# A change to a kernel

A Trainium2 kernel in Tile for eight cores. Each change is traced through the code before it is run; then its result is given, and at the end why.

## The inputs

From the reference program:

~~~python
kernel_name = 'mk_macaron_d1_jaxref_r4_ecf8da'
~~~

The reference program's inputs, by name, type and shape, before any split over the cores:

~~~text
L0_attn_x: bfloat16 [2, 1024, 512]
L0_attn_w_q: bfloat16 [512, 512]
L0_attn_w_k: bfloat16 [512, 512]
L0_attn_w_v: bfloat16 [512, 512]
L0_attn_w_o: bfloat16 [512, 512]
L0_ffn_weight: bfloat16 [512, 512]
L0_ffn_bias: bfloat16 [512]
L0_ffn_ln_gamma: bfloat16 [512]
L0_ffn_ln_beta: bfloat16 [512]
~~~

## The kernel

This version passes the check below.

~~~python
import numpy as np
import ml_dtypes
import concourse.bass as bass
import concourse.tile as tile
from concourse import mybir
from concourse.libnrt import ArmIdentity
from concourse.kernels.custom_comms.operand import get_peer_info
BF = mybir.dt.bfloat16
F32 = mybir.dt.float32
I16 = mybir.dt.int16
I32 = mybir.dt.int32
AF = mybir.ActivationFunctionType
AL = mybir.AluOpType
AX = mybir.AxisListType
ET = mybir.EngineType
SHIFT = 35.0
L_LO = 1e-25
L_HI = 1e33
LN_EPS = 1e-5
EPS_LL = 1e-10 / (1.0 + 1e-5)
HALF_LL = 0.5 * (1.0 + 1e-5) ** -0.5
SLOT = (0, 2, 1, 3)
SCALE = float(1.0 / np.sqrt(32.0))
def input_shard_spec():
    heads = (("core_b", "hbm"), None)
    return {
        "L0_attn_x": ("core_a", None, None),
        "L0_attn_w_q": heads,
        "L0_attn_w_k": heads,
        "L0_attn_w_v": heads,
    }
def _constants():
    ident = np.eye(128, dtype=np.float32)
    rot = np.zeros((128, 128), np.float32)
    for p in range(128):
        if p % 32 < 16:
            rot[p + 16, p] = -1.0
        else:
            rot[p - 16, p] = 1.0
    t = np.arange(1024, dtype=np.float32)
    inv = (1.0 / 10000.0 ** (np.arange(0, 32, 2, dtype=np.float32) / np.float32(32))).astype(np.float32)
    fr = np.outer(t, inv)
    emb = np.concatenate([fr, fr], -1)
    cos = np.tile(np.cos(emb).T, (4, 1))
    sin = np.tile(np.sin(emb).T, (4, 1))
    bf = ml_dtypes.bfloat16
    return (
        np.concatenate([ident, rot], 1).astype(bf),
        np.concatenate([cos, sin], 1).astype(np.float32),
    )
_BY = {}
for _k in range(128):
    _a = ArmIdentity(_k, n=128)
    _BY[_a.logical] = _a
def _peer(arm, r):
    dst = _BY[arm.logical - arm.logical % 8 + r].pa
    return get_peer_info(arm.pa, dst)
def kernel(tc, ins, outs):
    nc = tc.nc
    ident_np, trig_np = _constants()
    cst_d = nc.inline_tensor(ident_np, name="cst_tab")
    trig_d = nc.inline_tensor(trig_np, name="trig_tab")
    x_d = ins["L0_attn_x"][0]
    out_d = outs[0]
    with (
        tc.sbuf_pool(name="cpool", bufs=1) as cp,
        tc.sbuf_pool(name="wpool", bufs=1) as wp,
        tc.sbuf_pool(name="stat", bufs=4) as sp,
        tc.sbuf_pool(name="work", bufs=3) as wk,
        tc.sbuf_pool(name="probs", bufs=4) as pb,
        tc.psum_pool(name="psum", bufs=2) as pp,
    ):
        gat = [cp.tile([128, 4, 4, 128], BF, name="gat0"), cp.tile([128, 2, 4, 4, 64], BF, name="gat1")]
        PW = [128, 64, 64]
        crecv = [cp.tile([128, 4, PW[p]], BF, name=f"crecv{p}") for p in range(3)]
        yrecv = [cp.tile([PW[p], 8, 512], BF, name=f"yrecv{p}") for p in range(3)]
        frecv = cp.tile([1, 8, 16], F32, name="frecv")
        crecv_x = cp.tile([128, 4, 256], BF, name="crecv_x")
        yrecv_x = cp.tile([128, 8, 2, 512], BF, name="yrecv_x")
        pid = nc.sync.partition_id()
        with tc.collective(
            replica_groups=[list(range(8))],
            shared_outs=[b[:] for b in (*gat, *crecv, *yrecv, frecv, crecv_x, yrecv_x)],
            sems=17,
        ) as cc:
            g_sem, c_sem, y_sem = cc.sems[0:2], cc.sems[2:5], (cc.sems[5:7], cc.sems[7:9], cc.sems[9:11])
            f_sem, cx_sem, yx_sem, g2_sem, g3_sem = cc.sems[11], cc.sems[12], cc.sems[13:15], cc.sems[15], cc.sems[16]
            def group_send(jobs, with_flag=False):
                total, ftotal = {}, set()
                for arm in tc.SwitchCoreId([ET.Pool], n=128):
                    me = arm.logical % 8
                    g, j = me // 4 * 4, me % 4
                    order = (j ^ 2, j ^ 3, j ^ 1, j) if SLOT[j] < 2 else (j ^ 1, j, j ^ 2, j ^ 3)
                    for k, (dst_of, src_of, recvs) in enumerate(jobs):
                        for r in order:
                            info = _peer(arm, g + r)
                            sem = next(sem for sem, senders, _ in recvs if j in senders)
                            cc.remote_dma(
                                dst_of(j), src_of(r), remote_sem=sem,
                                pid=info.peer_pid, routing_id=info.peer_routing_id,
                                dma_engine_mask=info.peer_dma_mask,
                            )
                        for q, (_, senders, _) in enumerate(recvs):
                            inc = sum(
                                bin(_peer(_BY[arm.logical - me + g + x], me).peer_dma_mask).count("1") for x in senders
                            )
                            total.setdefault((k, q), set()).add(inc)
                    if with_flag:
                        finc = 0
                        for r in range(8):
                            info = _peer(arm, r)
                            cc.remote_dma(
                                frecv[:, me, :], flag[:], remote_sem=f_sem, pid=info.peer_pid,
                                routing_id=info.peer_routing_id, dma_engine_mask=info.peer_dma_mask,
                            )
                            finc += bin(_peer(_BY[arm.logical - me + r], me).peer_dma_mask).count("1")
                        ftotal.add(finc)
                for k, (_, _, recvs) in enumerate(jobs):
                    for q, (sem, _, bufs) in enumerate(recvs):
                        assert len(total[k, q]) == 1, total
                        cc.wait_inc(sem, total[k, q].pop(), acquire=bufs, expected_ns=2200)
                if with_flag:
                    assert len(ftotal) == 1, ftotal
                    cc.wait_inc(f_sem, ftotal.pop(), acquire=[frecv[:]], expected_ns=2200)
            region = tc.manual_schedule(engines={ET.PE, ET.Activation, ET.DVE})
            region.__enter__()
            wf = wp.tile([128, 4, 512], BF, name="wf")
            wv_ = ins["L0_ffn_weight"].rearrange("(o p) f -> p o f", p=128)
            cst = cp.tile([128, 256], BF, name="cst")
            nc.scalar.dma_start(out=wf[:, 0:2, :], in_=wv_[:, 0:2, :])
            nc.scalar.dma_start(out=wf[:, 2:4, :], in_=wv_[:, 2:4, :])
            nc.scalar.dma_start(out=cst[:], in_=cst_d[:, :])
            nc.scalar.preload_act_table_set("natural_log_exp_and_others")
            xs = cp.tile([128, 2, 512], BF, name="xs")
            j = pid % 4
            nc.sync.dma_start(out=xs[:, 0, :], in_=x_d[bass.ds((j % 2) * 256 + (j // 2) * 128, 128), :])
            nc.sync.dma_start(out=xs[0:64, 1, :], in_=x_d[bass.ds(j * 64 + 512, 64), :])
            nc.sync.dma_start(out=xs[64:128, 1, :], in_=x_d[bass.ds(j * 64 + 768, 64), :])
            gb = cp.tile([8, 128], BF, name="gb")
            nc.sync.dma_start(out=gb[0:4, :], in_=ins["L0_ffn_ln_gamma"].rearrange("(a p) -> a p", p=128))
            nc.sync.dma_start(out=gb[4:8, :], in_=ins["L0_ffn_ln_beta"].rearrange("(a p) -> a p", p=128))
            brow0 = cp.tile([1, 512], BF, name="brow0")
            nc.sync.dma_start(out=brow0[:], in_=ins["L0_ffn_bias"].rearrange("(a p) -> a p", a=1))
            wqkv = wp.tile([128, 3, 512], BF, name="wqkv")
            for i, n in enumerate(("L0_attn_w_k", "L0_attn_w_q", "L0_attn_w_v")):
                nc.sync.dma_start(out=wqkv[:, i, :], in_=ins[n][:, :])
            trig = cp.tile([128, 2, 1024], F32, name="trig")
            tv = trig_d[:, :].rearrange("p (a t) -> p a t", a=2)
            wo = wp.tile([128, 4, 512], BF, name="wo")
            nc.sync.dma_start(out=trig[:, :, 0:512], in_=tv[:, :, 0:512])
            nc.sync.dma_start(out=wo[:], in_=ins["L0_attn_w_o"].rearrange("(o p) f -> p o f", p=128))
            nc.sync.dma_start(out=trig[:, :, 512:1024], in_=tv[:, :, 512:1024])
            ident = cst[:, 0:128]
            rot = cst[:, 128:256]
            ones_f = cp.tile([128, 128], F32, name="ones_f")
            nc.vector.memset(ones_f[:], 1.0)
            ones_b = cp.tile([128, 128], BF, name="ones_b")
            nc.vector.memset(ones_b[:], 1.0)
            warm = cp.tile([128, 512], BF, name="warm_rhs")
            nc.vector.memset(warm[:], 0.0)
            eps_ll = cp.tile([128, 1], F32, name="eps_ll")
            nc.vector.memset(eps_ll[:], EPS_LL)
            eps_ln = cp.tile([128, 1], F32, name="eps_ln")
            nc.vector.memset(eps_ln[:], LN_EPS)
            nshift = cp.tile([128, 1], F32, name="nshift")
            nc.vector.memset(nshift[:], -SHIFT)
            mrow = cp.tile([128, 2, 128], BF, name="mrow")
            nc.gpsimd.memset(mrow[:], 0.0)
            nc.gpsimd.memset(mrow[:, 0, 64:128], 1.0)
            nc.gpsimd.memset(mrow[:, 1, 0:64], -1.0e30)
            vaug = cp.tile([128, 8, 4, 33], BF, name="vaug")
            nc.gpsimd.memset(vaug[:, :, :, 32:33], 1.0)
            def moments(src):
                n = src.shape[0]
                st = sp.tile([n, 6], F32, name="st", tag=f"st{n}")
                mv = sp.tile([n, 2], F32, name="mv", tag=f"mv{n}")
                nc.vector.bn_stats(st[:], src)
                nc.vector.bn_aggr(mv[:], st[:])
                return mv
            def rstd(mv, eps):
                n = mv.shape[0]
                rs = sp.tile([n, 1], F32, name="rs", tag=f"rs{n}")
                lnv = sp.tile([n, 1], F32, name="lnv", tag=f"lnv{n}")
                nc.scalar.activation(lnv[:], mv[:, 1:2], AF.Ln, bias=eps[0:n])
                nc.scalar.activation(rs[:], lnv[:], AF.Exp, scale=-0.5)
                return rs
            def ln_stats(src, eps):
                mv = moments(src)
                return mv, rstd(mv, eps)
            def dummy(n, where=None):
                if where is None:
                    where = pp.tile([128, 512], F32, name="warm", tag="big")[:]
                for _ in range(n):
                    nc.tensor.matmul(where, ones_b[:], warm[:], start=True, stop=True)
            def normed(src, mv, rs, tag):
                n = src.shape[0]
                xn = wk.tile([n, 512], BF, name="xn", tag=f"{tag}{n}", bufs=2)
                nc.vector.tensor_scalar(
                    out=xn[:], in0=src, scalar1=mv[:, 0:1], scalar2=rs[:], op0=AL.subtract, op1=AL.mult
                )
                return xn
            def transposed(xn, tag="m"):
                n = xn.shape[0]
                ps = pp.tile([128, 4, n], BF, name="t_ps", tag=tag)
                for ft in range(4):
                    nc.tensor.transpose(ps[:, ft, :], xn[:, ft * 128 : ft * 128 + 128], ident[0:n, 0:n])
                return ps
            def parts(xn, split, tag="m"):
                n = xn.shape[0]
                out = []
                for a, b in ((0, split), (split, 4)):
                    ps = pp.tile([128, b - a, n], BF, name="t_ps", tag=tag)
                    for ft in range(a, b):
                        nc.tensor.transpose(ps[:, ft - a, :], xn[:, ft * 128 : ft * 128 + 128], ident[0:n, 0:n])
                    out.append(ps)
                return out
            def normed_parts(src, mv, rs, split, tag):
                n = src.shape[0]
                xn = wk.tile([n, 512], BF, name="xn", tag=f"{tag}{n}", bufs=2)
                for c in (slice(0, 128 * split), slice(128 * split, 512)):
                    nc.vector.tensor_scalar(
                        out=xn[:, c], in0=src[:, c], scalar1=mv[:, 0:1], scalar2=rs[:], op0=AL.subtract, op1=AL.mult
                    )
                return xn
            brow = cp.tile([1, 512], BF, name="brow")
            nc.gpsimd.tensor_scalar(out=brow[:], in0=brow0[:], scalar1=0.5, scalar2=None, op0=AL.mult)
            asum = cp.tile([128, 3], F32, name="asum")
            junk = [wk.tile([128, 1024], BF, name=f"junk{i}", tag=f"junk{i}", bufs=1) for i in range(2)]
            wt_ps = []
            def w_transposes(os_):
                for o in os_:
                    for ft in range(4):
                        nc.tensor.transpose(
                            wt_ps[ft // 2][:, ft % 2, o * 128 : o * 128 + 128],
                            wf[:, o, ft * 128 : ft * 128 + 128], ident,
                        )
            def xt_evac(xt_ps):
                xt = wk.tile([128, 4, 128], BF, name="xt", tag="xt", bufs=2)
                for ft in range(4):
                    nc.scalar.activation(
                        xt[:, ft, :], xt_ps[:, ft, :], AF.Identity, scale=gcol[:, ft : ft + 1],
                        bias=gcol[:, 4 + ft : 5 + ft],
                    )
                return xt
            def ffn1(t, xt):
                for ft in range(4):
                    nc.tensor.matmul(ys[t][:], xt[:, ft, :], wt[:, ft, :], start=False, stop=(ft == 3))
            wti = wp.tile([128, 4, 512], I16, name="wti")
            wt = wp.tile([128, 4, 512], BF, name="wt")
            wT = wp.tile([128, 3, 4, 128], BF, name="wT")
            wR = wp.tile([128, 2, 4, 128], BF, name="wR")
            x1 = cp.tile([128, 2, 512], BF, name="x1")
            xn2t = [cp.tile([128, 4, 128], BF, name="xn2t0"), cp.tile([128, 2, 4, 64], BF, name="xn2t1")]
            g_job = [
                (lambda s: gat[0][:, SLOT[s]], lambda r: xn2t[0][:],
                 [(g_sem[0], (0, 2), [gat[0][:, 0:2]]), (g2_sem, (1, 3), [gat[0][:, 2:4]])]),
                (lambda s: gat[1][:, 0, s], lambda r: xn2t[1][:, 0], [(g_sem[1], range(4), [gat[1][:, 0]])]),
                (lambda s: gat[1][:, 1, s], lambda r: xn2t[1][:, 1], [(g3_sem, range(4), [gat[1][:, 1]])]),
            ]
            def rotated(i):
                src = wT[:, i].rearrange("p f (h a k) -> p (f h) a k", a=2, k=16)
                dst = wR[:, i].rearrange("p f (h a k) -> p (f h) a k", a=2, k=16)
                nc.vector.tensor_scalar(
                    out=dst[:, :, 0, :], in0=src[:, :, 1, :], scalar1=-1.0, scalar2=None, op0=AL.mult
                )
                nc.vector.tensor_copy(dst[:, :, 1, :], src[:, :, 0, :])
            ys = [pp.tile([128, 512], F32, name="y", tag="o") for _ in range(2)]
            spare = ys[1][:]
            dummy(7, spare)
            wt_ps += [pp.tile([128, 2, 512], BF, name="wt_ps", tag="big") for _ in range(2)]
            nc.scalar.activation(
                junk[0][:], wf[:, 0:2, :].rearrange("p a f -> p (a f)"), AF.Abs, accum_out=asum[:, 0:1]
            )
            nc.scalar.activation(junk[1][:, 0:512], wf[:, 2, :], AF.Abs, accum_out=asum[:, 1:2])
            nc.vector.tensor_reduce(
                out=asum[:, 2:3], in_=wf[:, 3, :], axis=AX.X, op=AL.add, apply_absolute_value=True
            )
            w_transposes((0, 1))
            mv0, rs0 = ln_stats(xs[:, 0, :], eps_ll)
            tot = pp.tile([128, 4], F32, name="tot", tag="m")
            nc.tensor.matmul(tot[:, 0:3], ones_f[:], asum[:], start=True, stop=True)
            w_transposes((2, 3))
            winv = cp.tile([128, 3], F32, name="winv")
            nc.vector.tensor_reduce(out=winv[:, 2:3], in_=tot[:, 0:3], axis=AX.X, op=AL.add)
            nc.vector.tensor_scalar(
                out=winv[:, 0:1], in0=winv[:, 2:3], scalar1=float(1.0 / (512 * 512)), scalar2=1e-5,
                op0=AL.mult, op1=AL.add,
            )
            nc.vector.reciprocal(winv[:, 1:2], winv[:, 0:1])
            gb_ps = pp.tile([128, 8], BF, name="gb_ps", tag="m")
            nc.tensor.transpose(gb_ps[:], gb[:], cst[0:8, 0:8])
            nc.tensor.matmul(ys[0][:], ident, xs[:, 0, :], start=True, stop=False)
            gcol = cp.tile([128, 8], F32, name="gcol")
            nc.vector.tensor_scalar(out=gcol[:, 0:4], in0=gb_ps[:, 0:4], scalar1=HALF_LL, scalar2=None, op0=AL.mult)
            nc.vector.tensor_scalar(out=gcol[:, 4:8], in0=gb_ps[:, 4:8], scalar1=0.5, scalar2=None, op0=AL.mult)
            for ft in range(2, 4):
                nc.scalar.activation(wti[:, ft, :], wt_ps[1][:, ft % 2, :], AF.Copy, scale=winv[:, 1:2])
            xn = normed(xs[:, 0, :], mv0, rs0, "xn")
            for ft in range(2):
                nc.vector.tensor_scalar(
                    out=wti[:, ft, :], in0=wt_ps[0][:, ft, :], scalar1=winv[:, 1:2], scalar2=None, op0=AL.mult,
                )
            dummy(1, spare)
            xt_ps = parts(xn, 2)
            dummy(4, spare)
            nc.tensor.matmul(ys[0][:], ones_b[0:1, :], brow[:], start=False, stop=False)
            def clip(ft):
                nc.vector.tensor_scalar(
                    out=wt[:, ft, :], in0=wti[:, ft, :], scalar1=-1.0, scalar2=1.0, op0=AL.max, op1=AL.min
                )
            xt = wk.tile([128, 4, 128], BF, name="xt", tag="xt", bufs=2)
            for ft in range(2):
                nc.scalar.activation(
                    xt[:, ft, :], xt_ps[0][:, ft, :], AF.Identity, scale=gcol[:, ft : ft + 1],
                    bias=gcol[:, 4 + ft : 5 + ft],
                )
            clip(0)
            clip(1)
            for ft in range(2, 4):
                nc.vector.tensor_scalar(
                    out=xt[:, ft, :], in0=xt_ps[1][:, ft - 2, :], scalar1=gcol[:, ft : ft + 1],
                    scalar2=gcol[:, 4 + ft : 5 + ft], op0=AL.mult, op1=AL.add,
                )
            clip(2)
            clip(3)
            dummy(1, spare)
            for ft in range(4):
                nc.tensor.matmul(ys[0][:], xt[:, ft, :], wt[:, ft, :], start=False, stop=(ft == 3))
            w_ps = pp.tile([128, 4, 4, 128], BF, name="w_ps", tag="big")
            for i in range(3):
                for ft in range(4):
                    nc.tensor.transpose(w_ps[:, i, ft, :], wqkv[:, i, ft * 128 : ft * 128 + 128], ident)
            woT = wp.tile([128, 4, 512], BF, name="woT")
            woC = wp.tile([128, 4, 512], BF, name="woC")
            x1C = cp.tile([128, 512], BF, name="x1C")
            wtg = wp.tile([128, 4, 512], BF, name="wtg")
            bcol = cp.tile([128, 4, 128], BF, name="bcol")
            nc.gpsimd.tensor_copy(
                bcol[:], gcol[:, 4:8].rearrange("p (a b) -> p a b", b=1).to_broadcast([128, 4, 128])
            )
            zb = cp.tile([128, 512], F32, name="zb")
            def prep_wo(half):
                w_ps = pp.tile([128, 2, 512], BF, name="wo_ps", tag="m")
                for o in range(4):
                    for f in range(2):
                        ft = 2 * half + f
                        nc.tensor.transpose(
                            w_ps[:, f, o * 128 : o * 128 + 128], wo[:, o, ft * 128 : ft * 128 + 128], ident
                        )
                return half, w_ps
            def evac_wo(state):
                half, w_ps = state
                nc.vector.tensor_copy(woT[:, 2 * half : 2 * half + 2, :], w_ps[:])
            def mean_wo():
                cm_ps = pp.tile([128, 4], F32, name="cm_ps", tag="m")
                for ft in range(4):
                    for o in range(4):
                        nc.tensor.matmul(
                            cm_ps[:, ft : ft + 1], wo[:, o, ft * 128 : ft * 128 + 128], ones_b[:, 0:1],
                            start=(o == 0), stop=(o == 3),
                        )
                cm = sp.tile([128, 4], F32, name="cm")
                nc.vector.tensor_scalar(out=cm[:], in0=cm_ps[:], scalar1=1.0 / 512, scalar2=None, op0=AL.mult)
                return cm
            mv1 = moments(xs[:, 1, :])
            rs1 = rstd(mv1, eps_ll)
            mv2 = moments(ys[0][:])
            xn = normed(xs[:, 1, :], mv1, rs1, "xn")
            nc.scalar.copy(wT[:, 0], w_ps[:, 0])
            rs2 = rstd(mv2, eps_ln)
            xn2 = normed_parts(ys[0][:], mv2, rs2, 3, "xn2")
            xt_ps = transposed(xn, "big")
            xt = wk.tile([128, 4, 128], BF, name="xt", tag="xt", bufs=2)
            def xt_part(fts):
                for ft in fts:
                    nc.scalar.activation(
                        xt[:, ft, :], xt_ps[:, ft, :], AF.Identity, scale=gcol[:, ft : ft + 1],
                        bias=gcol[:, 4 + ft : 5 + ft],
                    )
            xt_part((0, 1))
            dummy(2, spare)
            xt2_ps = parts(xn2, 3)
            nc.scalar.copy(xn2t[0][:, 0:3, :], xt2_ps[0][:])
            xt_part((2, 3))
            nc.vector.tensor_copy(xn2t[0][:, 3:4, :], xt2_ps[1][:])
            group_send(g_job[0:1])
            nc.tensor.matmul(ys[1][:], ident, xs[:, 1, :], start=True, stop=False)
            nc.tensor.matmul(ys[1][:], ones_b[0:1, :], brow[:], start=False, stop=False)
            w0 = prep_wo(0)
            ffn1(1, xt)
            nc.vector.tensor_copy(wT[:, 1], w_ps[:, 1])
            rotated(0)
            nc.scalar.copy(wT[:, 2], w_ps[:, 2])
            nc.scalar.copy(x1[:, 0, :], ys[0][:])
            def centre_wo(cm):
                for ft in range(4):
                    nc.vector.tensor_scalar(
                        out=woC[:, ft, :], in0=woT[:, ft, :], scalar1=cm[:, ft : ft + 1], scalar2=None,
                        op0=AL.subtract,
                    )
            def centre_x1():
                mv = moments(x1[:, 1, :])
                nc.vector.tensor_scalar(
                    out=x1C[:], in0=x1[:, 1, :], scalar1=mv[:, 0:1], scalar2=None, op0=AL.subtract
                )
            def prep_weight():
                for ft in range(4):
                    nc.vector.tensor_scalar(
                        out=wtg[:, ft, :], in0=wt[:, ft, :], scalar1=gcol[:, ft : ft + 1], scalar2=None, op0=AL.mult
                    )
            def prep_bias(z_ps, fts):
                if z_ps is None:
                    z_ps = pp.tile([128, 512], F32, name="z_ps", tag="m")
                    nc.tensor.matmul(z_ps[:], ones_b[0:1, :], brow[:], start=True, stop=False)
                for ft in fts:
                    nc.tensor.matmul(z_ps[:], bcol[:, ft, :], wt[:, ft, :], start=False, stop=(ft == 3))
                if 3 in fts:
                    nc.vector.tensor_copy(zb[:], z_ps[:])
                return z_ps
            rotated(1)
            evac_wo(w0)
            mv3 = moments(ys[1][:])
            rs3 = rstd(mv3, eps_ln)
            nmr = sp.tile([128, 1], F32, name="nmr")
            nc.vector.tensor_scalar(
                out=nmr[:], in0=mv3[:, 0:1], scalar1=rs3[:], scalar2=-1.0, op0=AL.mult, op1=AL.mult
            )
            xn2b = wk.tile([128, 512], BF, name="xn", tag="xn2128", bufs=2)
            nc.scalar.activation(xn2b[:], ys[1][:], AF.Identity, scale=rs3[:], bias=nmr[:])
            def send_tile1():
                xt2_ps = transposed(xn2b, "o")
                for k in range(2):
                    nc.scalar.copy(xn2t[1][:, k], xt2_ps[:, :, 64 * k : 64 * k + 64])
                nc.scalar.copy(x1[:, 1, :], ys[1][:])
                group_send(g_job[1:3])
            qk = [cp.tile([128, 1024], BF, name="kT"), cp.tile([128, 1024], BF, name="qT")]
            kT, qT = qk
            pend = {}
            def proj(which, g):
                ps = pp.tile([128, 2, 256], F32, name="pj", tag="m" if g else "big")
                for a, w in enumerate((wT,) if g else (wT, wR)):
                    for ft in range(4):
                        if g < 2:
                            tok = gat[0][:, 2 * g : 2 * g + 2, ft, :]
                        else:
                            tok = gat[1][:, g - 2, :, ft, :]
                        nc.tensor.matmul(ps[:, a, :], w[:, which, ft, :], tok, start=(ft == 0), stop=(ft == 3))
                if g:
                    sb = wk.tile([128, 256], BF, name="pj_sb", tag="pj_sb")
                    if g == 1:
                        nc.scalar.copy(sb[:], ps[:, 0, :])
                    else:
                        nc.vector.tensor_copy(sb[:], ps[:, 0, :])
                    pend[which, g] = (ps, sb)
                else:
                    pend[which, g] = (ps, None)
            def rope(which, g):
                ps, sb = pend.pop((which, g))
                cs = slice(256 * g, 256 * g + 256)
                if sb is not None:
                    nc.tensor.matmul(ps[:, 1, :], rot, sb[:], start=True, stop=True)
                tmp = wk.tile([128, 2, 256], F32, name="tmp", tag="tmp")
                nc.vector.tensor_tensor(out=tmp[:], in0=ps[:, 0:2, :], in1=trig[:, :, cs], op=AL.mult)
                eng = nc.gpsimd if which == 0 else nc.vector
                eng.tensor_tensor(out=qk[which][:, cs], in0=tmp[:, 0, :], in1=tmp[:, 1, :], op=AL.add)
            def vproj(g, n=2):
                ps = pp.tile([128, 4, 128], F32, name="vps", tag="o" if g < 2 else "m")
                for k in range(n):
                    for ft in range(4):
                        if g < 2:
                            nc.tensor.matmul(
                                ps[:, k, :], gat[0][:, 2 * g + k, ft, :], wT[:, 2, ft, :],
                                start=(ft == 0), stop=(ft == 3),
                            )
                            continue
                        for b in range(2):
                            nc.tensor.matmul(
                                ps[64 * b : 64 * b + 64, k, :],
                                gat[1][:, g - 2, 2 * k + b, ft, :],
                                wT[:, 2, ft, :], start=(ft == 0), stop=(ft == 3),
                            )
                eng = nc.scalar.copy if g < 2 else nc.vector.tensor_copy
                eng(vaug[:, 2 * g : 2 * g + n, :, 0:32], ps[:, 0:n, :].rearrange("p k (h d) -> p k h d", h=4))
            PIECES = [[(0, 1), (2, 3)], [(4, 5)], [(6, 7)]]
            ctxT = [cp.tile([128, 256 * len(g)], BF, name=f"ctxT{p}") for p, g in enumerate(PIECES)]
            CHUNKS = {
                (0, 1): [[0, 1]], (2, 3): [[0, 1], [2, 3]], (4, 5): [[0, 1], [2, 3], [4, 5]],
                (6, 7): [[0, 1], [2, 3], [4, 5], [6, 7]],
            }
            UNITS = [(grp, kts, pair) for grp in CHUNKS for kts in CHUNKS[grp] for pair in range(2)]
            o_tiles = {}
            probs = {}
            def scores(i):
                grp, kts, pair = UNITS[i]
                s_ps = pp.tile([128, 2, 512], F32, name="s_ps", tag="big")
                segs = []
                col = 0
                for kt in kts:
                    qs = [q for q in grp if q >= kt]
                    n = 128 * len(qs)
                    for hh in range(2):
                        h = 2 * pair + hh
                        hp = slice(32 * h, 32 * h + 32)
                        kc = kT[hp, kt * 128 : kt * 128 + 128]
                        c0, q0 = col, qs[0] * 128
                        if kt in grp:
                            nc.tensor.matmul(
                                s_ps[:, hh, col : col + 128], mrow[hp.start : hp.start + 1, 0, :],
                                mrow[hp.start : hp.start + 1, 1, :], start=True, stop=False,
                            )
                            nc.tensor.matmul(
                                s_ps[:, hh, col : col + 128], kc, qT[hp, q0 : q0 + 128], start=False, stop=True
                            )
                            c0, q0 = c0 + 128, q0 + 128
                        if c0 < col + n:
                            nc.tensor.matmul(
                                s_ps[:, hh, c0 : col + n], kc, qT[hp, q0 : (qs[-1] + 1) * 128], start=True, stop=True
                            )
                    for q in qs:
                        segs.append((kt, q, col))
                        col += 128
                pt = pb.tile([128, 2, 512], BF, name="pt", tag="pt")
                nc.scalar.activation(pt[:, :, 0:col], s_ps[:, :, 0:col], AF.Exp, bias=nshift[:], scale=SCALE)
                probs[i] = (pt, segs)
            def open_bank(grp):
                if grp not in o_tiles:
                    bank = pp.tile([128, 512], F32, name="o_ps", tag="o")
                    o_tiles[grp] = [bank[:, 0:264].rearrange("p (a h d) -> p a h d", a=2, h=4), 0, bank]
            def weigh(i):
                grp, kts, pair = UNITS[i]
                open_bank(grp)
                o_ps = o_tiles[grp][0]
                total = 4 * sum(q + 1 for q in grp)
                pt, segs = probs.pop(i)
                for kt, q, c0 in segs:
                    for hh in range(2):
                        h = 2 * pair + hh
                        k = o_tiles[grp][1]
                        nc.tensor.matmul(
                            o_ps[:, grp.index(q), h, :], pt[:, hh, c0 : c0 + 128], vaug[:, kt, h, :],
                            start=(k == 0), stop=(k == total - 1),
                        )
                        o_tiles[grp][1] += 1
            def keep_warm(grp, n):
                open_bank(grp)
                for _ in range(n):
                    nc.tensor.matmul(
                        o_tiles[grp][2][:, 264:512], ones_b[:], warm[:, 0:248], start=o_tiles[grp][1] == 0,
                        stop=o_tiles[grp][1] == 0,
                    )
            def to_ctx(cq, dst, split=1):
                n = cq.shape[1]
                c_ps = pp.tile([128, n, 128], BF, name="c_ps", tag="m")
                for i in range(n):
                    nc.tensor.transpose(c_ps[:, i, :], cq[:, i, :], ident)
                if split == 2:
                    nc.vector.tensor_copy(dst, c_ps[:, 0, :].rearrange("p (a t) -> p a t", a=2))
                else:
                    nc.vector.tensor_copy(dst.rearrange("p (n t) -> p n t", n=n), c_ps[:])
            eq = cp.tile([128, 4, 8], BF, name="eq")
            flag = cp.tile([1, 16], F32, name="flag")
            def normalise(k):
                grp = (2 * k, 2 * k + 1)
                o_ps = o_tiles[grp][0]
                ls = o_ps[:, :, :, 32:33]
                lc = sp.tile([128, 2, 4, 1], F32, name="lc", tag="lc")
                nc.vector.tensor_scalar(out=lc[:], in0=ls, scalar1=L_HI, scalar2=L_LO, op0=AL.min, op1=AL.max)
                rl = sp.tile([128, 2, 4, 1], F32, name="rl", tag="rl")
                nc.vector.reciprocal(rl[:], lc[:])
                cq = wk.tile([128, 2, 4, 32], BF, name="cq", tag="cq")
                nc.vector.tensor_tensor(
                    out=cq[:], in0=o_ps[:, :, :, 0:32], in1=rl[:].to_broadcast([128, 2, 4, 32]), op=AL.mult
                )
                nc.vector.tensor_tensor(
                    out=eq[:, k].rearrange("p (a b c) -> p a b c", a=2, c=1), in0=lc[:], in1=ls, op=AL.is_equal
                )
                pend["n", k] = cq
            def context(k):
                cq = pend.pop(("n", k))
                p = max(k - 1, 0)
                to_ctx(
                    cq[:].rearrange("p a h d -> p a (h d)"),
                    ctxT[p][:, 256 * (k % 2) : 256 * (k % 2) + 256] if p == 0 else ctxT[p][:],
                )
            def exact():
                ctx_x = cp.tile([128, 4, 256], BF, name="ctx_x")
                for q in range(8):
                    cqs = wk.tile([128, 1, 128], BF, name="cqs", tag="cqs", bufs=2)
                    nk = 128 * (q + 1)
                    qc = slice(128 * q, 128 * q + 128)
                    for h in range(4):
                        hp = slice(32 * h, 32 * h + 32)
                        s2 = pp.tile([128, 1024], F32, name="s2", tag="big")
                        for k0 in range(0, nk, 512):
                            k1 = min(k0 + 512, nk)
                            nc.tensor.matmul(s2[:, k0:k1], qT[hp, qc], kT[hp, k0:k1], start=True, stop=True)
                        mx = sp.tile([128, 3], F32, name="mx", tag="mx", bufs=2)
                        nc.vector.memset(mx[:, 1:2], -3.0e38)
                        nc.vector.tensor_reduce(out=mx[:, 0:1], in_=s2[:, 0 : nk - 64], axis=AX.X, op=AL.max)
                        nc.vector.tensor_reduce(
                            out=mx[64:128, 1:2], in_=s2[64:128, nk - 64 : nk], axis=AX.X, op=AL.max
                        )
                        nc.vector.tensor_tensor(out=mx[:, 2:3], in0=mx[:, 0:1], in1=mx[:, 1:2], op=AL.max)
                        dg = wk.tile([128, 128], BF, name="dg", tag="dg", bufs=2)
                        nc.vector.tensor_scalar(
                            out=dg[:], in0=ident, scalar1=mx[:, 2:3], scalar2=-1.0, op0=AL.mult, op1=AL.mult
                        )
                        st = pp.tile([128, 1024], F32, name="sT", tag="big")
                        for kt in range(q + 1):
                            kc = slice(128 * kt, 128 * kt + 128)
                            if kt == q:
                                nc.tensor.matmul(st[:, kc], mrow[hp.start : hp.start + 1, 0, :], mrow[hp.start : hp.start + 1, 1, :], start=True, stop=False)
                            nc.tensor.matmul(st[:, kc], kT[hp, kc], qT[hp, qc], start=kt != q, stop=False)
                            nc.tensor.matmul(st[:, kc], ones_b[:], dg[:], start=False, stop=True)
                        pt = pb.tile([128, 1024], BF, name="ptx", tag="pt")
                        nc.scalar.activation(pt[:, 0:nk], st[:, 0:nk], AF.Exp, scale=SCALE)
                        o2 = pp.tile([128, 33], F32, name="o2", tag="m")
                        for kt in range(q + 1):
                            nc.tensor.matmul(
                                o2[:], pt[:, 128 * kt : 128 * kt + 128], vaug[:, kt, h, :],
                                start=(kt == 0), stop=(kt == q),
                            )
                        r2 = sp.tile([128, 1], F32, name="r2", tag="r2", bufs=2)
                        nc.vector.reciprocal(r2[:], o2[:, 32:33])
                        nc.vector.tensor_scalar(
                            out=cqs[:, 0, hp], in0=o2[:, 0:32], scalar1=r2[:], scalar2=None, op0=AL.mult
                        )
                    if q < 4:
                        to_ctx(cqs[:], ctx_x[:, SLOT[q], 0:128])
                    else:
                        r, col = 2 * (q % 2), 128 + 64 * (q // 2 - 2)
                        to_ctx(cqs[:], ctx_x[:, r : r + 2, col : col + 64], split=2)
                return ctx_x
            def piece_job(p):
                w = PW[p]
                def mine(r):
                    r = r if p else SLOT[r]
                    return ctxT[p][:, r * w : r * w + w]
                return (lambda s: crecv[p][:, s, :], mine, [(c_sem[p], range(4), [crecv[p][:]])])
            def project(cr, sel, t, part, o=None):
                n = cr.shape[2]
                if part == 0:
                    o = pp.tile([n, 512], F32, name="op", tag="m")
                    if sel is not None:
                        nc.tensor.matmul(o[:], sel, x1[:, t, :], start=True, stop=False)
                for s in ((0, 1), (2, 3))[part] if sel is None else ((0,), (1, 2, 3))[part]:
                    nc.tensor.matmul(o[:], cr[:, s, :], woT[:, s, :], start=sel is None and s == 0, stop=(s == 3))
                return o
            def tail_moments(o, t):
                x2 = wk.tile([128, 512], BF, name="x2", tag="x2", bufs=2)
                nc.vector.tensor_tensor(out=x2[:], in0=o[:], in1=x1[:, t, :], op=AL.add)
                mv = moments(x2[:])
                x2z = wk.tile([128, 512], F32, name="x2z", tag="x2z", bufs=2)
                nc.gpsimd.tensor_tensor(out=x2z[:], in0=x2[:], in1=zb[:], op=AL.add)
                return x2, x2z, mv
            def tail_norm(state):
                x2, x2z, mv = state
                return x2z, normed(x2[:], mv, rstd(mv, eps_ll), "xn")
            def tail_in(state):
                x2z, xn = state
                y = pp.tile([128, 512], F32, name="y2", tag="o")
                xt_ps = transposed(xn)
                xt = wk.tile([128, 4, 128], BF, name="xt", tag="xt", bufs=2)
                nc.vector.tensor_copy(xt[:], xt_ps[:])
                return x2z, y, xt
            def tail_mm(state, fts):
                x2z, y, xt = state
                for ft in fts:
                    nc.tensor.matmul(y[:], xt[:, ft, :], wtg[:, ft, :], start=(ft == 0), stop=(ft == 3))
            def tail_out(state):
                x2z, y, xt = state
                yo = wk.tile([128, 512], BF, name="yo", tag="yo128", bufs=2)
                nc.vector.tensor_tensor(out=yo[:], in0=y[:], in1=x2z[:], op=AL.add)
                return yo
            def project_of(p, part, o=None):
                return project(crecv[p], None if p == 0 else cst[:, 64 * (p - 1) : 64 * p], min(p, 1), part, o)
            def centred(p):
                xT = wk.tile([128, 4, 64], BF, name="xT", tag="xT", bufs=2)
                sq = wk.tile([128, 4, 64], BF, name="sq", tag="sq", bufs=2)
                sel = cst[:, 64 * (p - 1) : 64 * p]
                x_ps = []
                for hf in range(2):
                    ps = pp.tile([128, 2, 64], F32, name="x_ps", tag="big")
                    for f in range(2):
                        cs = slice(128 * (2 * hf + f), 128 * (2 * hf + f) + 128)
                        nc.tensor.matmul(ps[:, f, :], x1C[:, cs], sel, start=True, stop=False)
                        for r in range(4):
                            nc.tensor.matmul(ps[:, f, :], woC[:, r, cs], crecv[p][:, r, :], start=False, stop=(r == 3))
                    x_ps.append(ps)
                for k in range(2):
                    nc.scalar.activation(sq[:, 2 * k : 2 * k + 2, :], x_ps[k][:], AF.Square)
                    nc.vector.tensor_copy(xT[:, 2 - 2 * k : 4 - 2 * k, :], x_ps[1 - k][:])
                return xT, sq
            def row_scale(sq):
                v_ps = pp.tile([64, 1], F32, name="v_ps", tag="o")
                for ft in range(4):
                    nc.tensor.matmul(v_ps[:], sq[:, ft, :], ones_b[:, 0:1], start=(ft == 0), stop=(ft == 3))
                lnv = sp.tile([64, 1], F32, name="lnv", tag="lnv64")
                rs = sp.tile([64, 1], F32, name="rs", tag="rs64")
                nc.scalar.activation(lnv[:], v_ps[:], AF.Ln, scale=1.0 / 512, bias=eps_ll[0:64])
                nc.scalar.activation(rs[:], lnv[:], AF.Exp, scale=-0.5)
                return rs
            def ffn2(xT, rs, o):
                z = wk.tile([64, 512], F32, name="z", tag="z", bufs=2)
                nc.vector.tensor_tensor(out=z[:], in0=o[:], in1=zb[0:64, :], op=AL.add)
                yo = wk.tile([64, 512], BF, name="yo", tag="yo64", bufs=2)
                y = [pp.tile([64, 256], F32, name="y2", tag="o") for _ in range(2)]
                for hf in range(2):
                    c = slice(256 * hf, 256 * hf + 256)
                    for ft in (2, 3, 0, 1):
                        nc.tensor.matmul(y[hf][:], xT[:, ft, :], wtg[:, ft, c], start=(ft == 2), stop=(ft == 1))
                    nc.vector.scalar_tensor_tensor(
                        out=yo[:, c], in0=y[hf][:], scalar=rs[:], in1=z[:, c], op0=AL.mult, op1=AL.add
                    )
                return yo
            def send_out(p, yo):
                for arm in tc.SwitchCoreId([ET.Pool, ET.SP], n=128):
                    me = arm.logical % 8
                    info = _peer(arm, 0)
                    slot = me if p else me // 4 * 4 + SLOT[me % 4]
                    if me:
                        cc.remote_dma(
                            yrecv[p][:, slot, :], yo[:], remote_sem=y_sem[p][me // 4], pid=info.peer_pid,
                            routing_id=info.peer_routing_id, dma_engine_mask=info.peer_dma_mask,
                        )
                    else:
                        t0 = (0, 512, 768)[p]
                        nc.sync.dma_start(out=out_d[0, t0 : t0 + PW[p], :], in_=yo[:])
            def store_out(p, batches=(0, 1)):
                w = PW[p]
                t0 = (0, 512, 768)[p]
                for arm in tc.SwitchCoreId([ET.Pool, ET.SP], n=128):
                    if arm.logical % 8:
                        continue
                    for b in batches:
                        lo = 1 - b
                        inc = sum(
                            bin(_peer(_BY[arm.logical + 4 * b + r], 0).peer_dma_mask).count("1")
                            for r in range(lo, 4)
                        )
                        got = yrecv[p][:, 4 * b + lo : 4 * b + 4, :]
                        cc.wait_inc(y_sem[p][b], inc, acquire=[got])
                        nc.sync.dma_start(
                            out=out_d[b, t0 + lo * w : t0 + 4 * w, :].rearrange("(j p) f -> p j f", p=w), in_=got
                        )
            H = {}
            fill = {
                0: lambda: (proj(0, 2), proj(1, 2)),
                1: lambda: (rope(0, 2), rope(1, 2)),
                2: lambda: (normalise(0), keep_warm((2, 3), 3)),
                3: lambda: (vproj(2), keep_warm((2, 3), 1)),
                4: lambda: (context(0), proj(0, 3)),
                5: lambda: (proj(1, 3), normalise(1)),
                6: lambda: (rope(0, 3), rope(1, 3), keep_warm((4, 5), 2)),
                7: lambda: prep_bias(None, range(4)),
                8: lambda: (context(1), group_send([piece_job(0)]), vproj(3), prep_weight()),
                9: lambda: evac_wo(prep_wo(1)),
                10: lambda: (H.update(a=project_of(0, 0)), centre_wo(mean_wo())),
                11: lambda: (project_of(0, 1, H["a"]), normalise(2), H.update(a=tail_moments(H["a"], 0))),
                12: lambda: (context(2), group_send([piece_job(1)]), centre_x1(), keep_warm((6, 7), 3)),
                13: lambda: (H.update(a=tail_norm(H["a"])), keep_warm((6, 7), 3)),
                14: lambda: keep_warm((6, 7), 4),
                15: lambda: H.update(a=tail_in(H["a"])),
                16: lambda: tail_mm(H["a"], (0, 1)),
                17: lambda: (tail_mm(H["a"], (2, 3)), send_out(0, tail_out(H["a"]))),
                18: lambda: keep_warm((6, 7), 1),
            }
            proj(0, 0)
            proj(1, 0)
            rope(0, 0)
            rope(1, 0)
            proj(0, 1)
            proj(1, 1)
            send_tile1()
            scores(0)
            rope(0, 1)
            scores(1)
            rope(1, 1)
            vproj(0, 4)
            for i in range(len(UNITS)):
                if i + 2 < len(UNITS):
                    scores(i + 2)
                weigh(i)
                fill.get(i, lambda: None)()
            normalise(3)
            xB, sqB = centred(1)
            oB = project_of(1, 0)
            context(3)
            group_send([piece_job(2)])
            store_out(0)
            project_of(1, 1, oB)
            cnt = pp.tile([1, 32], F32, name="cnt", tag="o")
            nc.tensor.matmul(cnt[:], ones_b[:, 0:1], eq[:].rearrange("p a b -> p (a b)"), start=True, stop=True)
            bad = sp.tile([1, 1], F32, name="bad")
            nc.vector.tensor_reduce(out=bad[:], in_=cnt[:], axis=AX.X, op=AL.add)
            nc.vector.tensor_scalar(
                out=flag[:], in0=bad[:].to_broadcast([1, 16]), scalar1=4095.5, scalar2=None, op0=AL.is_lt
            )
            group_send([], with_flag=True)
            rsB = row_scale(sqB)
            send_out(1, ffn2(xB, rsB, oB))
            store_out(1)
            xC, sqC = centred(2)
            anybad = sp.tile([1, 1], F32, name="anybad")
            nc.vector.tensor_reduce(
                out=anybad[:], in_=frecv[:].rearrange("p a b -> p (a b)"), axis=AX.X, op=AL.add
            )
            flag_i = sp.tile([1, 1], I32, name="flag_i")
            nc.vector.tensor_copy(flag_i[:], anybad[:])
            oC = project_of(2, 0)
            project_of(2, 1, oC)
            rsC = row_scale(sqC)
            send_out(2, ffn2(xC, rsC, oC))
            store_out(2)
            v = nc.values_load(flag_i[:])
            with tc.If(v > 0):
                ctx_x = exact()
                group_send([(lambda s: crecv_x[:, s, :], lambda r: ctx_x[:, r, :], [(cx_sem, range(4), [crecv_x[:]])])])
                y_x = cp.tile([128, 2, 512], BF, name="y_x")
                for t in range(2):
                    cr = crecv_x[:, :, 128 * t : 128 * t + 128]
                    o = project(cr, None, t, 0)
                    project(cr, None, t, 1, o)
                    st = tail_in(tail_norm(tail_moments(o, t)))
                    tail_mm(st, range(4))
                    yt = tail_out(st)
                    nc.vector.tensor_copy(y_x[:, t, :], yt[:])
                for arm in tc.SwitchCoreId([ET.Pool, ET.SP], n=128):
                    me = arm.logical % 8
                    info = _peer(arm, 0)
                    cc.remote_dma(
                        yrecv_x[:, me], y_x[:], remote_sem=yx_sem[me // 4], pid=info.peer_pid,
                        routing_id=info.peer_routing_id, dma_engine_mask=info.peer_dma_mask,
                    )
                    if me == 0:
                        for b in range(2):
                            inc = sum(
                                bin(_peer(_BY[arm.logical + 4 * b + r], 0).peer_dma_mask).count("1")
                                for r in range(4)
                            )
                            got = yrecv_x[:, 4 * b : 4 * b + 4]
                            cc.wait_inc(yx_sem[b], inc, acquire=[got])
                            for r in range(4):
                                t0 = 128 * SLOT[r]
                                nc.sync.dma_start(out=out_d[b, t0 : t0 + 128, :], in_=got[:, r, 0, :])
                            for t0, rows in ((512, 0), (768, 64)):
                                nc.sync.dma_start(
                                    out=out_d[b, t0 : t0 + 256, :].rearrange("(j p) f -> p j f", p=64),
                                    in_=got[rows : rows + 64, :, 1, :],
                                )
            region.__exit__(None, None, None)
~~~

## The check

Each version is built for the chip and then run in the instruction-level simulator with its race detector on. The run must end, and the outputs must be finite and agree with the reference within bounds. A version can fail by a data race, a semaphore race, a deadlock, NaN or inf, wrong values, a read of memory that it has not written, or a refusal by the build. The simulator fills memory that was never written with NaN and refuses most reads of bytes that still belong to an earlier tile. Tile gives a tile its slot at its first write; tiles of one tag take their slots in the order in which the code first writes them, while other ready work may be reordered; a deadlock over slots is found when the kernel is built. The race detector takes semaphore waits and drains, with what follows from them, as order. Queue order serves between TensorE's matmuls and transposes, except in the row-tile case below; on another engine it does not order a compute instruction's write after an earlier compute instruction's read, whatever the distance. It also counts as data races, when nothing orders them, two engines on one PSUM bank and 32-partition quadrant, reads included; two matmuls from different row tiles of one tiling mode into one bank and quadrant; and two Pool instructions in which different Q7 cores both read or both write the same 16 partitions, the cores being counted from each operand's start partition. A wait on an engine's compute instruction covers its earlier compute instructions. Most reads of SBUF or PSUM bytes last written under another tensor's name are refused, padding included.

## Change 1, to the kernel above

~~~diff
--- before.py
+++ after.py
@@ -650,14 +650,14 @@
                 x2 = wk.tile([128, 512], BF, name="x2", tag="x2", bufs=2)
                 nc.vector.tensor_tensor(out=x2[:], in0=o[:], in1=x1[:, t, :], op=AL.add)
                 mv = moments(x2[:])
+                return x2, mv
+            def tail_norm(state):
+                x2, mv = state
+                return x2, normed(x2[:], mv, rstd(mv, eps_ll), "xn")
+            def tail_in(state):
+                x2, xn = state
                 x2z = wk.tile([128, 512], F32, name="x2z", tag="x2z", bufs=2)
                 nc.gpsimd.tensor_tensor(out=x2z[:], in0=x2[:], in1=zb[:], op=AL.add)
-                return x2, x2z, mv
-            def tail_norm(state):
-                x2, x2z, mv = state
-                return x2z, normed(x2[:], mv, rstd(mv, eps_ll), "xn")
-            def tail_in(state):
-                x2z, xn = state
                 y = pp.tile([128, 512], F32, name="y2", tag="o")
                 xt_ps = transposed(xn)
                 xt = wk.tile([128, 4, 128], BF, name="xt", tag="xt", bufs=2)
@@ -674,7 +674,7 @@
                 return yo
             def project_of(p, part, o=None):
                 return project(crecv[p], None if p == 0 else cst[:, 64 * (p - 1) : 64 * p], min(p, 1), part, o)
-            def centred(p):
+            def centred(p, eng=nc.vector.tensor_copy):
                 xT = wk.tile([128, 4, 64], BF, name="xT", tag="xT", bufs=2)
                 sq = wk.tile([128, 4, 64], BF, name="sq", tag="sq", bufs=2)
                 sel = cst[:, 64 * (p - 1) : 64 * p]
@@ -689,7 +689,7 @@
                     x_ps.append(ps)
                 for k in range(2):
                     nc.scalar.activation(sq[:, 2 * k : 2 * k + 2, :], x_ps[k][:], AF.Square)
-                    nc.vector.tensor_copy(xT[:, 2 - 2 * k : 4 - 2 * k, :], x_ps[1 - k][:])
+                    eng(xT[:, 2 - 2 * k : 4 - 2 * k, :], x_ps[1 - k][:])
                 return xT, sq
             def row_scale(sq):
                 v_ps = pp.tile([64, 1], F32, name="v_ps", tag="o")
@@ -747,20 +747,20 @@
             fill = {
                 0: lambda: (proj(0, 2), proj(1, 2)),
                 1: lambda: (rope(0, 2), rope(1, 2)),
-                2: lambda: (normalise(0), keep_warm((2, 3), 3)),
-                3: lambda: (vproj(2), keep_warm((2, 3), 1)),
-                4: lambda: (context(0), proj(0, 3)),
-                5: lambda: (proj(1, 3), normalise(1)),
-                6: lambda: (rope(0, 3), rope(1, 3), keep_warm((4, 5), 2)),
-                7: lambda: prep_bias(None, range(4)),
-                8: lambda: (context(1), group_send([piece_job(0)]), vproj(3), prep_weight()),
-                9: lambda: evac_wo(prep_wo(1)),
-                10: lambda: (H.update(a=project_of(0, 0)), centre_wo(mean_wo())),
+                2: lambda: (normalise(0), keep_warm((2, 3), 2)),
+                3: lambda: vproj(2),
+                4: lambda: context(0),
+                5: lambda: (proj(0, 3), normalise(1)),
+                6: lambda: proj(1, 3),
+                7: lambda: (context(1), group_send([piece_job(0)]), rope(0, 3), rope(1, 3)),
+                8: lambda: evac_wo(prep_wo(1)),
+                9: lambda: (vproj(3), prep_weight()),
+                10: lambda: H.update(a=project_of(0, 0)),
                 11: lambda: (project_of(0, 1, H["a"]), normalise(2), H.update(a=tail_moments(H["a"], 0))),
-                12: lambda: (context(2), group_send([piece_job(1)]), centre_x1(), keep_warm((6, 7), 3)),
-                13: lambda: (H.update(a=tail_norm(H["a"])), keep_warm((6, 7), 3)),
-                14: lambda: keep_warm((6, 7), 4),
-                15: lambda: H.update(a=tail_in(H["a"])),
+                12: lambda: (context(2), group_send([piece_job(1)]), centre_x1(), H.update(z=prep_bias(None, (0,)))),
+                13: lambda: (H.update(a=tail_norm(H["a"])), prep_bias(H["z"], (1, 2))),
+                14: lambda: (prep_bias(H["z"], (3,)), H.update(cm=mean_wo())),
+                15: lambda: (H.update(a=tail_in(H["a"])), centre_wo(H["cm"])),
                 16: lambda: tail_mm(H["a"], (0, 1)),
                 17: lambda: (tail_mm(H["a"], (2, 3)), send_out(0, tail_out(H["a"]))),
                 18: lambda: keep_warm((6, 7), 1),
@@ -783,7 +783,7 @@
                 weigh(i)
                 fill.get(i, lambda: None)()
             normalise(3)
-            xB, sqB = centred(1)
+            xB, sqB = centred(1, nc.scalar.copy)
             oB = project_of(1, 0)
             context(3)
             group_send([piece_job(2)])
~~~

### Trace

1. The hunks, in order.
 - `tail_moments`/`tail_norm`/`tail_in`: the Pool add that makes `x2z` (`wk`, tag `x2z`, F32) moves from the moments stage to the start of `tail_in`. The tuples become `(x2, mv)`, then `(x2, xn)`.
 - `centred(p, eng=nc.vector.tensor_copy)`: the `xT` evacuation engine becomes a parameter, reading `x_ps` (tag "big").
 - `fill`: `proj(0,3)` moves 4 to 5, `proj(1,3)` 5 to 6, and the two `rope(.,3)` 6 to 7. `context(1)` plus `group_send([piece_job(0)])` move 8 to 7. `evac_wo(prep_wo(1))` moves 9 to 8, and `vproj(3)`, `prep_weight()` 8 to 9. `prep_bias` moves from 7 and is split over 12, 13, 14. `mean_wo` goes 10 to 14 and `centre_wo` 10 to 15. Most `keep_warm` calls go. PSUM tags touched: "m" (2 slots) and "o" (2 slots).
 - The call `centred(1, nc.scalar.copy)`.

2. The tail state. `tail_moments` returns two values and `tail_norm` unpacks two. `tail_norm` returns `x2, normed(...)`, and `tail_in` unpacks `x2, xn` and returns `x2z, y, xt` as before. The `exact` path chains `tail_in(tail_norm(tail_moments(o, t)))` with the same shapes. Is `zb` written before the moved add? The copy `nc.vector.tensor_copy(zb[:], z_ps[:])` runs when `3 in fts`, which is now fill 14; the add is in fill 15. It is written first. Had the add stayed in fill 11, it would have preceded the write, so the move belongs to the split. `x2` and `zb` are SBUF, which Pool may read. Closed.

3. `centred` with `nc.scalar.copy`. It reads `x_ps[1-k]` (F32 PSUM) and writes BF SBUF, legal for ScalarE. `Square` on `x_ps[k]` is on the same engine, so no second engine reads these banks. Both reads follow the PE matmuls by tile dependencies. The other call, `centred(2)`, keeps the default. Closed.

4. Attention dependencies of the later group 3. Units: (0,1) gives 0-1, (2,3) gives 2-5, (4,5) gives 6-11, (6,7) gives 12-19. The first use of columns 768-1023 of `qT` is `scores(12)`, written at i = 10; `rope(1,3)` is in fill 7. `kT` for kt 6 is first used in unit 18. `vaug` for kt 6, 7 is first read by `weigh(18)`, with `vproj(3)` in fill 9. `normalise(1)` in fill 5 follows `weigh(5)`, the last unit of (2,3), and `context(1)` in fill 7 follows it. Data order closes.

5. The "m" slots, by hand. The pool is `tc.psum_pool(name="psum", bufs=2)`, and `proj` allocates with `tag="m" if g else "big"`, so for g = 3 each call takes one "m" slot.
 - Fill 3: `vproj(2)` takes "m", released by its `vaug` copy.
 - Fill 4: `context(0)` takes "m" for `c_ps`, released by the `tensor_copy` to `ctxT[0]`.
 - Fill 5: `proj(0,3)`, first write of `pj`, slot A. It is stored as `pend[0,3] = (ps, sb)`.
 - Fill 6: `proj(1,3)`, slot B, stored as `pend[1,3]`.
 - Fill 7, in tuple order: `context(1)` first. `to_ctx` makes `c_ps = pp.tile([128, n, 128], BF, name="c_ps", tag="m")`, and its first write is `nc.tensor.transpose(c_ps[:, i, :], ...)`. That is a third "m" tile.

6. Can slot A or B be free by then? A tile is released after all its accessors. The remaining accessors of `pend[0,3]` are in `rope(0,3)`: `nc.tensor.matmul(ps[:, 1, :], rot, sb[:], start=True, stop=True)` and the DVE `tensor_tensor` over `ps[:, 0:2, :]`. Those of `pend[1,3]` are in `rope(1,3)`. Both ropes come after `context(1)` in the fill 7 tuple. So neither slot is free when the transposes are reached.

7. Could the rope matmul go ahead of the transposes? Everything is inside `tc.manual_schedule(engines={ET.PE, ET.Activation, ET.DVE})`, which names PE. By that name the PE stream keeps the written order: transposes into `c_ps`, then the `rot` matmul. The transpose waits for a release that needs a PE instruction queued behind it. The Trainium skill says PE reorders only LDWEIGHTS and that matmuls start and complete in program order, so the chip does not undo this either. That is a cycle: `c_ps` waits on `pj` release, which waits on `rope(0,3)`, which waits on the PE stream past the transpose.

8. Does the earlier kernel depend on such overtaking anywhere? There the two group 3 projections were in fills 4 and 5 and the ropes in 6, with no "m" tile between. `proj(0,2), proj(1,2)` are followed by both ropes in fill 1 with none between. Between `proj(.,1)` and `rope(.,1)` sits `send_tile1`, whose transposes use tag "o", with `scores` on "big". So while two `pj` tiles are pending, that code never asks for a third "m" slot. The new fill 7 does.

9. The rest of "m". Fill 8: `wo_ps`. Fill 9: `vps`. Fill 10: `op` held as `H["a"]`, released by the `x2` add in 11. Fill 12: `c_ps` of `context(2)` and then `z_ps`, held open to 14. Fill 14: the `zb` copy, then `cm_ps` as the third tile, with the `c_ps` slot already released in 12. Fill 15: `t_ps`, with `z_ps` and `cm_ps` both read. At most two are live there. `z_ps` accumulates alone in its bank: start on the `brow` matmul, stop at ft = 3. Closed.

10. "o" and the removed `keep_warm` calls. Every `keep_warm((g), ..)` sat after a `weigh` of that group, so `open_bank` had already run. Columns 264:512 are never read. `y2`, made in fill 15 and first written in fill 16, takes the bank of (4,5), read last by `normalise(2)` in fill 11. Closed.

11. `woC` and `woT`. `evac_wo(prep_wo(1))` in fill 8 completes `woT` before `project_of(0,0)` in fill 10 and `centre_wo` in 15. `centred(1)` comes after the loop. `cm` sits in `sp` from 14 to 15 under its own tag. `prep_weight` in 9 precedes `tail_mm` in 16. Closed.

12. Weighing. One fault stands: fill 7 asks for a third "m" slot while both are held by `pj` tiles whose last accesses are written after it on the same ordered PE stream. It does not depend on timing, and it is met when slots are assigned, before any numbers exist. The forecast is a deadlock over slots, found at build. The residual doubt is whether the managed order lets the rope matmul pass the transposes.

Verdict before the run: it deadlocks (chance of passing: 7 in 100).

### Result

The version deadlocked.

~~~text
concourse.bass_interp.DeadlockException: Deadlock detected!
Tile c_ps_2211 (needed by I-2212, InstMatmult from kernel.py::555) is waiting for a slot of tag 'm' of pool 'psum' (bufs=2); all of that tag's slots are held by pj_2159, pj_2189.
If the tiles on a line above must be live at the same time, raise bufs= for their tag or give some of them another tag.
Core 0, ins I-2213, InstMatmult from kernel.py::555 deadlocked waiting for instruction I-2212, InstMatmult from kernel.py::555 to start in instruction I-2213
Core 0, ins I-2214, InstTensorCopy from kernel.py::559 deadlocked waiting for instruction I-2213, InstMatmult from kernel.py::555 to complete in instruction I-2214
Core 0, ins I-2214, InstTensorCopy from kernel.py::559 deadlocked waiting for instruction I-2212, InstMatmult from kernel.py::555 to complete in instruction I-2214
Core 0, ins I-2215, BassTileSwitchBlock from kernel.py::90 deadlocked waiting for instruction I-2214, InstTensorCopy from kernel.py::559 to complete in instruction I-2215
Core 0, ins I-2728, InstRemoteWaitInc from kernel.py::121 deadlocked waiting for instruction I-2231, InstRemoteDMAHostgenTriggerAnt from kernel.py::98 to start in instruction I-2728
Core 0, ins I-2728, InstRemoteWaitInc from kernel.py::121 deadlocked waiting for instruction I-2659, InstRemoteDMAHostgenTriggerAnt from kernel.py::98 to start in instruction I-2728
Core 0, ins I-2728, InstRemoteWai
~~~

## Trying a fix

Steps 5 to 7 found it: c_ps_2211 is the tile of context(1) in fill 7, and pj_2159 and pj_2189 are those of proj(0,3) and proj(1,3), holding both "m" slots. Writing both ropes before context(1) frees them.

~~~diff
--- before.py
+++ after.py
@@ -753,5 +753,5 @@
                 5: lambda: (proj(0, 3), normalise(1)),
                 6: lambda: proj(1, 3),
-                7: lambda: (context(1), group_send([piece_job(0)]), rope(0, 3), rope(1, 3)),
+                7: lambda: (rope(0, 3), rope(1, 3), context(1), group_send([piece_job(0)])),
                 8: lambda: evac_wo(prep_wo(1)),
                 9: lambda: (vproj(3), prep_weight()),
~~~

Each rope uses its existing pj tile and asks for no new PSUM slot, so a slot comes free before c_ps is first written. The send stays in fill 7, ahead of project_of(0, 0) in fill 10. In later fills at most two "m" tiles are live: c_ps with z_ps, z_ps with cm_ps, later op with c_ps. The tile sizes are unchanged. The remaining risk is a second fault in the split bias or the delayed Pool add, hidden by the early stop. Chance of passing: 91 in 100.

The patched version passed the check.

The run confirms that the reordered fill 7 builds and that the split bias, the later Pool add and the `nc.scalar.copy` evacuation pass with it, though none was tested alone and the patched version was not run on a chip. The patch cures the fault for the check. It keeps every stage move of the change and gives up only starting `context(1)` and its send ahead of the ropes. By the code, `c_ps` needs only one slot, so writing `rope(0, 3)` alone before `context(1)` should free enough; that smaller patch was not run.

## Why change 1 failed

A tag's slot passes to a new tile only after the last access of an earlier holder, and inside `tc.manual_schedule` the PE accesses keep their written order. The two slots come from `bufs=2`, and the kept order is borne out by the build's message. Before the change, both ropes stood in fill 6 and `context(1)` in fill 8, so both slots were released before the new tile's first write.

On a chip. The build stops while the instructions are being ordered, so no program exists and nothing reaches a chip.

The trace in hindsight. Steps 5 and 6 decided it and hold. Step 7 took the kept PE order from the name `manual_schedule`, whose body is not printed; the message bears out that the rope matmul did not pass the transposes. The pass of the patched version, which keeps the split `prep_bias`, the moved `x2z` add and `nc.scalar.copy` in `centred(1, ...)`, agrees with the closures in steps 2, 3 and 9 to 11 as far as the simulator goes.

To carry over. When calls are moved between stages of a manually ordered PSUM pipeline, list for each tag the tiles still awaiting a later access at every new allocation. If that count already equals `bufs`, the accesses that free one slot must be able to run without the new tile's first write: none of them, nor anything that they wait for, may stand behind that write in the kept order of its engine or depend on it in another way.
